# A change to a kernel

A Trainium2 kernel in raw Bass. Each change is traced through the code before it is run; then its result is given, and at the end why.

## The kernel

This version passes the check below. Parts that the changes do not touch are left out, as marked.

~~~python
from contextlib import ExitStack
import concourse.bass as bass
from concourse import mybir
F32 = mybir.dt.float32
F16 = mybir.dt.float16
BF16 = mybir.dt.bfloat16
I32 = mybir.dt.int32
ALU = mybir.AluOpType
ACT = mybir.ActivationFunctionType
AX_X = mybir.AxisListType.X
# ... lines 11 to 20 stand in the diff
LN_EPS = 1e-5
BN_EPS = 1e-5
def gnn_resnorm_kernel(nc, x, src, dst, edge_attr, etype, norm, weight, w_comp, bias0,
                       eps, w1, b1, gamma, beta, w2, b2, out):
    N, F = x.shape
    E = src.shape[0]
    B = weight.shape[0]
    R = w_comp.shape[0]
# ... lines 29 to 34 stand in the diff
    GROUPS = T // GROUP
    NP = N + WIN - 1
    WIDE = 125
# ... lines 38 to 43 left out
    PQ = 13
    PIECES = TQ // PQ
    assert TQ % PQ == 0 and PIECES == 8 and GROUP <= PQ and PQ * 4 * B <= 512 and PQ >= GROUP
    HIGHS = -(-N // P)
    KEYS = HIGHS * WIN
    FAR = 4096.0
    PAIRS = GROUPS // PAIR
# ... lines 51 to 56 stand in the diff
    relations = nc.dram_tensor("relations", (4, TQ, P), F16, kind="Internal").ap()
    adjacency = nc.dram_tensor("adjacency", (P, PAIRS, HIGHS * SPREAD), F16, kind="Internal").ap()
    x1_table = nc.dram_tensor("x1_table", (N, F), F32, kind="Internal").ap()
    with ExitStack() as ctx:
        def sb(name, shape, dt=F32):
            return ctx.enter_context(nc.sbuf_tensor(name, shape, dt))
        def sem(name):
            return ctx.enter_context(nc.semaphore(name))
        attrs = sb("attrs", [P, 2 * GROUP, F])
        weighted = sb("weighted", [P, 2, GROUP, B, WIN])
        weighted_flat = weighted[:, :, :, :, :].rearrange("p s t b n -> p (s t b n)")
        rows_a = attrs[0:TQ, :, :].rearrange("p (i q) f -> p i q f", q=4)
# ... lines 69 to 82 stand in the diff
        coef_flat = coef[:, :, :].rearrange("p t b -> p (t b)")
        adj_flat = sb("adj_flat", [P, max(2 * HIGHS * SPREAD, 4 * PQ * P + 2 * T)], F16)
        adj_ring = adj_flat[:, 0:2 * HIGHS * SPREAD].rearrange("p (s n) -> p s n", s=2)
        assert B * WIDE <= B * F
        dst_t = adj_flat[:, 4 * PQ * P:4 * PQ * P + 2 * T].bitcast(F32)
# ... lines 88 to 93 stand in the diff
        comp_diag = sb("comp_diag", [P, 4, B])
        comp_left = sb("comp_left", [P, 4, B])
        comp_parts = sb("comp_parts", [P, 3, 4 * B], BF16)
        ident = sb("ident", [P, P])
        ident16 = sb("ident16", [P, P], F16)
        iota_key = sb("iota_key", [P, KEYS], F16)
# ... lines 100 to 117 left out
        eps_col = sb("eps_col", [P, 1])
# ... lines 119 to 125 stand in the diff
        src_slots = sb("src_slots", [P, RING * GROUP], I32)
        hot = sb("hot", [P, 2, GROUP, WIN])
        wide_hot_sb = weighted_flat[:, B * F + 2 * H:B * F + 2 * H + WIDE]
# ... lines 129 to 150 left out
        ln_std = sb("ln_std", [P, 2, CT])
# ... lines 152 to 166 stand in the diff
        norm_in = sem("norm_in")
# ... lines 168 to 172 left out
        cols_ready = sem("cols_ready")
        rows_ready = sem("rows_ready")
        comp_split = sem("comp_split")
        src_turned = sem("src_turned")
# ... lines 177 to 183 stand in the diff
        relations_out = sem("relations_out")
        etype_in = [sem(f"etype_in{i}") for i in range(4)]
        hot_built = sem("hot_built")
# ... lines 187 to 204 stand in the diff
        parts_step = sem("parts_step")
# ... lines 206 to 210 left out
        wide_slot = [sem(f"wide_slot{r}") for r in range(2)]
# ... lines 212 to 247 left out
        def wait_alone(engine, semaphore, value):
            engine.wait_ge(semaphore, value)
            engine.sem_inc(passed, 1)
        def read_flag(engine, which):
            engine.wait_ge(flag_ready, 1)
            return nc.values_load(wide_flag[0:1, 0:1], engines=(which,), min_val=0, max_val=1,
                                  skip_runtime_bounds_check_because="a comparison's result")
        def chunk_pipeline(engine, *stages, order=None):
            def step(k, s):
                for lag in order or range(len(stages)):
                    stage = stages[lag]
                    if stage is None or isinstance(k, int) and not 0 <= k - lag <= CHUNKS:
                        continue
                    rest = isinstance(k, int) and k - lag == CHUNKS
                    stage(k - lag, (s - lag) % 2, REST if rest else CHUNK)
# ... lines 263 to 277 left out
        attr_tiles = edge_attr[0:(T - 1) * P, :].rearrange("(t p) f -> p t f", p=P)
        last_edges = slice(E - P, E)
        @block.sync
        def _(sp):
# ... lines 282 to 291 stand in the diff
            load_rows(etype_rows, etype, etype_rows_in)
# ... lines 293 to 297 left out
            sp.dma_start(x_table[full:N, F:ROW], ident16[0:N - full, :].bitcast(F32)).then_inc(table_ready, 16)
# ... lines 299 to 303 left out
            with sp.Fori(0, PIECES // 4) as i:
                for s in range(4):
                    wait_alone(sp, hot_built, i * 4 + s + 1)
                    for q in range(4):
                        sp.dma_start(etype_bc[32 * q:32 * q + 32, s, :],
                                     relations[q, bass.ds((i * 4 + s) * PQ, PQ), :].rearrange("t e -> (t e)")
# ... lines 310 to 341 stand in the diff
                    wait_alone(sp, nbr_mm, b + 1)
                    sp.dma_start(adj_blocks[s].rearrange("p g h n -> p (g h n)"),
                                 adjacency[:, bass.ds(b * BLOCK, BLOCK), :].rearrange("p g n -> p (g n)")
                                 ).then_inc(adj_in[s], 16)
                load_block(0, 0)
            with sp.Else():
                def load_attr(t, rows):
                    wait_alone(sp, wide_tile[0], t + 1)
                    sp.dma_start(attrs[:, 0, :], rows).then_inc(wide_attr, 16)
# ... lines 351 to 393 left out
        def _(pool):
            nc.gpsimd.memset(ident[:, :], 0.0).then_inc(const_ready, 1)
# ... lines 396 to 400 left out
            nc.gpsimd.iota(iota_win[:, :], [[1, WIN]], base=0, channel_multiplier=0, **IMPRECISE).then_inc(const_ready, 1)
# ... lines 402 to 408 left out
            pool.wait_ge(const_ready, 10)
# ... lines 410 to 432 stand in the diff
                        pool.wait_ge(x1_out[1], 16 * (CHUNKS // 2 + 1))
                        pool.wait_ge(parts_ready, CHUNKS + 1)
                    with pool.Fori(0, T) as t:
                        wait_alone(pool, wide_slot[r], t + 1)
                        pool.indirect_dma_start(
                            gathered[:, 0, 0:table.shape[1]], None, table[:, :],
                            bass.IndirectOffsetOnAxis(src_slots[:, 0:1], 0)).then_inc(wide_gather[r], 16)
        @block.scalar
        def _(act):
            act.sem_inc(agg_relu, 2)
            act.sem_inc(out_ready, 2 * CT)
            act.sem_inc(x1_t_ready, 2)
            act.sem_inc(hidden_ready, 4)
            act.dma_start(x_table[:, 0:F], x[:, :]).then_inc(table_ready, 16)
            act.wait_ge(comp_zeroed, 1)
            for q in range(4):
# ... lines 449 to 461 stand in the diff
            act.dma_start(bias0_col[:, :], bias0.rearrange("(p a) -> p a", a=1)).then_inc(weights_in, 16)
            act.dma_start(b2_col[:, :], b2.rearrange("(p a) -> p a", a=1)).then_inc(weights_in, 16)
            for col, vec in ((b1_col, b1), (gamma_col, gamma), (beta_col, beta)):
# ... lines 465 to 469 left out
            def load_weights():
                act.dma_start(w_base, weight.rearrange("b i o -> i b o")).then_inc(weights_in, 16)
                act.dma_start(w1_sb, w1[:, :]).then_inc(weights_in, 16)
                act.dma_start(w2_sb, w2.rearrange("(j p) o -> p j o", p=P)).then_inc(weights_in, 16)
            def zero_adjacency(s, j):
# ... lines 475 to 516 stand in the diff
                load_weights()
# ... lines 518 to 529 left out
            def keep_x1(k, s, n):
                act.wait_ge(x1_turned, k + 3)
                nc.scalar.activation(x1_t[:, span(k, n)], psum[:, 4 + s, 0:n], ACT.Copy).then_inc(x1_t_ready, 1)
# ... lines 533 to 559 left out
        @block.tensor
# ... lines 561 to 582 stand in the diff
            turn(rel_rows, 1)
            turn(dstf_rows, 2)
            turn(key_rows, 3).then_inc(turned, 1)
            def coefficient_products(m, s):
                pe.wait_ge(hot_built, m + 5)
                pe.wait_ge(coef_ready, m + 1)
                for j in range(PQ):
                    for part in range(3):
                        last = nc.tensor.matmul(psum[:, 6 + s % 2, j * 4 * B:(j + 1) * 4 * B],
                                                etype_hot[:, s, j * P:(j + 1) * P], comp_parts[:, part, :],
                                                start=(part == 0), stop=(part == 2))
                last.then_inc(coef_mm, 1)
# ... lines 595 to 597 left out
            with pe.Fori(0, PIECES // 4) as i:
                for s in range(4):
                    coefficient_products(i * 4 + s, s)
# ... lines 601 to 641 stand in the diff
                    pe.wait_ge(x1_t_ready, k + 1)
                    for i, rows in tiles_of(REST if k == CHUNKS else CHUNK):
                        for c in range(3):
                            last = nc.tensor.matmul(psum[:, 4 + k % 2, i * P:i * P + rows],
                                                    x1_parts[0:rows, k * CT + i, c, :], ident16[0:rows, 0:rows],
                                                    start=(c == 0), stop=(c == 2))
                    last.then_inc(x1_turned, 1)
            def neighbours():
                def block_sums(i, b, s, first=False):
                    pe.wait_ge(adj_in[s], i * 16 + 16)
                    pe.wait_ge(nbr_added, b * BLOCK + BLOCK + 1)
# ... lines 653 to 655 left out
                    for h in range(HIGHS):
                        if first and h >= (CHUNKS - 2) * CT and h % CT == 0:
                            pe.wait_ge(parts_ready, h // CT + 1)
                        for c in range(3):
                            last = nc.tensor.matmul(psum[:, s, 0:BLOCK * SPREAD], x1_parts[:, h, c, :],
                                                    adj_blocks[s][:, :, h, :], start=(h + c == 0),
                                                    stop=(h == HIGHS - 1 and c == 2))
                    last.then_inc(nbr_mm, 1)
# ... lines 664 to 713 left out
            def turn_x1(k, s, n):
# ... lines 715 to 720 left out
                last.then_inc(x1_turned, 1)
# ... lines 722 to 724 left out
            def into_hidden(k, s, n):
                pe.wait_ge(hidden_ready, k * 2 + 2)
                for j in range(2):
                    last = nc.tensor.matmul(psum[:, 2 * s + j, 0:n], w1_sb[:, j * P:(j + 1) * P],
                                            sums[:, B, span(k, n)], start=True, stop=True)
                last.then_inc(hidden_mm, 1)
# ... lines 731 to 733 left out
            def into_out(k, s, n):
                pe.wait_ge(relu_ready, k * 2 + 2)
                pe.wait_ge(out_t_ready, k + 1)
                for j in range(2):
                    last = nc.tensor.matmul(psum[:, s, 0:n], w2_sb[:, j, :], relu_stage[:, s, j, 0:n],
                                            start=(j == 0), stop=(j == 1))
                last.then_inc(out_mm, 1)
# ... lines 741 to 746 left out
        def _(dve):
            steps = [0]
            def link(instruction):
                steps[0] += 1
                instruction.then_inc(prep, 1)
# ... lines 752 to 759 stand in the diff
            dve.sem_inc(wide_tile[0], 1)
            dve.sem_inc(wide_tile[1], 1)
            dve.sem_inc(x1_ready, 2 * CT)
            dve.sem_inc(res_ready[0], 2)
            dve.sem_inc(out_t_ready, 2)
# ... lines 765 to 768 left out
            link(nc.vector.tensor_scalar(comp_parts[:, 0, :], comp, 1.0, None, ALU.mult))
            link(nc.vector.tensor_tensor(comp_rest, comp, comp_parts[:, 0, :], ALU.subtract))
# ... lines 771 to 791 stand in the diff
                nc.vector.tensor_scalar(etype_hot[:, s, :], etype_bc[:, s, :], relation_col[:, 0:1], None,
                                        ALU.is_equal).then_inc(hot_built, 1)
# ... lines 794 to 812 stand in the diff
                relation_hot(0, s, s)
            dve.wait_ge(relations_out, 16)
# ... lines 815 to 835 stand in the diff
                nc.vector.tensor_copy(dst_t[:, :], psum[:, 2, 0:T])
                dve.wait_ge(const_ready, 13)
                link(nc.vector.tensor_scalar(own_col[:, :], iota_col[:, :], float(P - FRESH), None, ALU.is_ge))
                last_cols = [cols[:, T - 1:T] for cols in (rel_t, key_t, dst_t)]
                for last_col in last_cols:
                    last = nc.vector.tensor_scalar(last_col, last_col, FAR, own_col[:, 0:1], ALU.add, ALU.mult)
                link(last)
                for last_col in last_cols:
                    last = nc.vector.tensor_scalar(last_col, last_col, -FAR, None, ALU.add)
# ... lines 845 to 847 left out
            for s in range(4):
# ... lines 849 to 852 left out
                if s == 1:
                    dve.wait_ge(coef_ready, 4)
                    for g in range(2):
                        places_hot(g, g)
                        weight_hot(g, g)
            for s in range(4):
                coefficients(4 + s, s)
# ... lines 860 to 906 stand in the diff
                    for j in range(BLOCK):
                        window = sums_flat[:, bass.ds(firsts[j] + B * NP, SPREAD)]
                        dve.wait_ge(nbr_added, b * BLOCK + 2 * BLOCK + 1 + j)
                        nc.vector.tensor_tensor(window, psum[:, s, j * SPREAD:(j + 1) * SPREAD], window,
                                                ALU.add).then_inc(nbr_added, 1)
# ... lines 912 to 915 left out
                dve.wait_ge(nbr_added, PAIRS + 2 * BLOCK + 1)
            def edge_round(r):
# ... lines 918 to 922 left out
                with dve.Else():
                    adds = 2 if r == 0 else 1
                    with dve.Fori(0, T) as t:
                        with dve.Fori(0, WIDES) as w:
                            j = t * WIDES + w
                            dve.wait_ge(wide_add[r], j * adds + 1)
                            nc.vector.tensor_scalar(wide_hot_sb[:, :], iota_wide[:, :], wide_starts[:, bass.ds(w, 1)],
                                                    dst_t[:, bass.ds(t, 1)], ALU.add, ALU.is_equal).then_inc(wide_hot[r], 1)
                            if r == 0:
                                dve.wait_ge(wide_hot[r], j + 1)
                                nc.vector.tensor_tensor(
                                    wide_weighted[:, :, :], wide_hot_sb[:, :].unsqueeze(1).to_broadcast([P, B, WIDE]),
                                    coef[:, bass.ds(t, 1), :].rearrange("p t b -> p (t b)").unsqueeze(2)
                                    .to_broadcast([P, B, WIDE]), ALU.mult).then_inc(wide_select, 1)
# ... lines 937 to 1056 left out
~~~

## The check

Each version is built for the chip and then run in the instruction-level simulator with its race detector on. The run must end, and the outputs must be finite and agree with the reference within bounds. A version can fail by a data race, a semaphore race, a deadlock, NaN or inf, wrong values, a read of memory that it has not written, or a refusal by the build. The simulator fills memory that was never written with NaN and refuses most reads of bytes that still belong to an earlier tile.

## Change 1, to the kernel above

~~~diff
--- before.py
+++ after.py
@@ -11,10 +11,13 @@
 AX_XY = mybir.AxisListType.XY
 ENGINE = mybir.EngineType
 P = 128
-WIN = 16
+WIN = 20
 GROUP = 8
+UNIT = 2
 RING = 4
 PAIR = 2
+KEYRING = 4
+SLOTS = 4
 SPREAD = 144
 BLOCK = 2
 CHUNK = 512
@@ -29,6 +32,8 @@
     H = w1.shape[1]
     assert F == P and H == 2 * P and R == 32
     T = -(-E // P)
+    U = T // UNIT
+    GU = GROUP // UNIT
     FRESH = E - (T - 1) * P
     TQ = T // 4
     assert T == 4 * TQ and T % (GROUP * RING) == 0 and 0 < FRESH <= P
@@ -51,6 +56,9 @@
     BLOCKS = PAIRS // BLOCK
     ROW = F + P // 2
     assert PAIR * GROUP * P <= 2048 and KEYS <= 512 and FAR > KEYS and BLOCKS % 2 == 1
+    PU = PAIR * GU
+    RU = RING * GU
+    assert T == U * UNIT and 4 % UNIT == 0
     assert GROUPS == PAIR * PAIRS and PAIRS == BLOCK * BLOCKS and RING == PAIR * BLOCK and BLOCK * SPREAD <= 512
     assert HIGHS * SPREAD % GROUP == 0
     x_table = nc.dram_tensor("x_table", (N, ROW), F32, kind="Internal").ap()
@@ -69,14 +77,14 @@
         rows_b = weighted_flat[0:TQ, :].rearrange("p (i q f) -> p i q f", q=4, f=F)
         src_rows, high_rows, dst_rows = rows_a[:, 0].bitcast(I32), rows_a[:, 1].bitcast(I32), rows_a[:, 2].bitcast(I32)
         srcf_rows, dstf_rows, rel_rows, norm_rows, key_rows = rows_a[:, 3], rows_b[:, 0], rows_b[:, 1], rows_b[:, 2], rows_b[:, 3]
-        base_col = sb("base_col", [TQ, 4])
-        high_col = sb("high_col", [TQ, 4])
-        span_col = sb("span_col", [TQ, 4])
-        src_t = sb("src_t", [P, T])
+        base_col = sb("base_col", [TQ, 2])
+        high_col = sb("high_col", [TQ, 2])
+        src_i = sb("src_i", [P, T], I32)
         rel_t = sb("rel_t", [P, T])
         norm_t = sb("norm_t", [P, T])
         key_t = sb("key_t", [P, T])
-        base_row = sb("base_row", [1, GROUPS, 2 * GROUP], I32)
+        base_row = sb("base_row", [1, GROUPS, 2, GU], I32)
+        extremes = sb("extremes", [1, 8])
         flags = sb("flags", [1, 8])
         wide_flag = sb("wide_flag", [1, 1], I32)
         coef = sb("coef", [P, T, B])
@@ -88,6 +96,8 @@
         etype_bc = adj_flat[:, 0:4 * PQ * P].rearrange("p (s e) -> p s e", s=4)
         etype_rows = coef_flat[0:TQ, 0:4 * P].bitcast(I32).rearrange("p (q e) -> p q e", q=4)
         etype16_rows = coef_flat[0:TQ, 4 * P:6 * P].bitcast(F16).rearrange("p (q e) -> p q e", q=4)
+        high_row, unit_row, step_row = (coef_flat[0:1, (8 + 2 * i) * P:(8 + 2 * i) * P + U] for i in range(3))
+        assert U <= 2 * P
         etype_hot_flat = sb("etype_hot", [P, 2 * PQ * P])
         etype_hot = etype_hot_flat[:, :].bitcast(BF16).rearrange("p (s e) -> p s e", s=4)
         relation_col = sb("relation_col", [P, 1])
@@ -119,7 +129,7 @@
         one_eps = sb("one_eps", [P, 1])
         sums_flat = sb("sums_flat", [P, (B + 1) * NP + SPREAD])
         sums = sums_flat[:, 0:(B + 1) * NP].rearrange("p (b n) -> p b n", n=NP)
-        key_hot = etype_hot_flat[:, 0:GROUP * KEYS].bitcast(F16).rearrange("p (s t n) -> p s t n", s=2, n=KEYS)
+        key_hot = etype_hot_flat[:, 0:KEYRING * UNIT * KEYS // 2].bitcast(F16).rearrange("p (s t n) -> p s t n", t=UNIT, n=KEYS)
         x1_t = etype_hot_flat[:, 0:N]
         gathered = sb("gathered", [P, RING * GROUP, ROW])
         gathered_flat = gathered[:, :, :].rearrange("p t f -> p (t f)")
@@ -152,15 +162,16 @@
         ln_rstd = sb("ln_rstd", [P, 2, CT])
         ln_shift = sb("ln_shift", [P, 2, CT])
         psum = ctx.enter_context(nc.psum_tensor("psum", [P, 8, 512], F32))
-        def tile_psum(slot, i):
-            c = (i % 3) * (B + 1) * WIN
-            return psum[:, 3 * slot + i // 3, c:c + (B + 1) * WIN].rearrange("p (b n) -> p b n", n=WIN)
+        def unit_psum(u):
+            return psum[:, u % SLOTS, 0:(B + 1) * WIN].rearrange("p (b n) -> p b n", n=WIN)
         def wide_psum(b):
             return psum[:, b // 4, (b % 4) * WIDE:(b % 4 + 1) * WIDE]
-        count_stage = norm_t[:, 0:KEYS].bitcast(F16).rearrange("p (s h n) -> p s h n", s=2, n=WIN)
-        assert KEYS <= T
-        def adj_psum(j):
-            return psum[:, 6 + j % 2, 0:KEYS]
+        def adj_psum(u):
+            return psum[:, 4 + u % SLOTS, 0:KEYS]
+        def adj_counts(u):
+            return adj_psum(u).rearrange("p (h n) -> p h n", n=WIN)
+        def pair_counts(p):
+            return adj_ring[:, p % 2, :].rearrange("p (h n) -> p h n", n=SPREAD)
         const_ready = sem("const_ready")
         src_in = sem("src_in")
         rows_in = sem("rows_in")
@@ -177,7 +188,7 @@
         cols_turned = sem("cols_turned")
         turned = sem("turned")
         norm_turned = sem("norm_turned")
-        src_t_ready = sem("src_t_ready")
+        src_i_ready = sem("src_i_ready")
         flag_ready = sem("flag_ready")
         etype_rows_in = sem("etype_rows_in")
         etype16_ready = sem("etype16_ready")
@@ -187,18 +198,17 @@
         coef_mm = sem("coef_mm")
         coef_ready = sem("coef_ready")
         zeroed = sem("zeroed")
-        slots_ready = sem("slots_ready")
-        gather_in = [sem(f"gather_in{i}") for i in range(RING)]
+        gather_in = [sem(f"gather_in{i}") for i in range(RU)]
         attrs_in = [sem(f"attrs_in{i}") for i in range(2)]
         hot_ready = sem("hot_ready")
         select_ready = sem("select_ready")
-        tile_mm = sem("tile_mm")
+        counts_mm = sem("counts_mm")
         sums_mm = sem("sums_mm")
         added = sem("added")
-        key_ready = sem("key_ready")
+        keys_ready = sem("keys_ready")
         adj_zeroed = sem("adj_zeroed")
-        adj_copied = sem("adj_copied")
-        adj_added = sem("adj_added")
+        counts_copied = sem("counts_copied")
+        counts_added = sem("counts_added")
         adj_out = [sem(f"adj_out{i}") for i in range(2)]
         table_ready = sem("table_ready")
         ident_ready = sem("ident_ready")
@@ -282,10 +292,10 @@
             for s in range(2):
                 sp.sem_inc(x1_out[s], 16)
             def load_rows(rows, ap, signal):
-                sp.dma_start(rows[:, 0:3, :],
-                             ap[0:3 * TQ * P].rearrange("(q t e) -> t q e", t=TQ, e=P)).then_inc(signal, 16)
-                sp.dma_start(rows[0:TQ - 1, 3, :],
-                             ap[3 * TQ * P:(T - 1) * P].rearrange("(t e) -> t e", e=P)).then_inc(signal, 16)
+                sp.dma_start(rows[0:TQ - 1, :, :],
+                             ap[0:(T - 4) * P].rearrange("(t q e) -> t q e", q=4, e=P)).then_inc(signal, 16)
+                sp.dma_start(rows[TQ - 1:TQ, 0:3, :],
+                             ap[(T - 4) * P:(T - 1) * P].rearrange("(t q e) -> t q e", q=3, e=P)).then_inc(signal, 16)
                 sp.dma_start(rows[TQ - 1:TQ, 3, :],
                              ap[last_edges].rearrange("(t e) -> t e", e=P)).then_inc(signal, 16)
             load_rows(src_rows, src, src_in)
@@ -310,32 +320,27 @@
                                      .partition_broadcast(32)).then_inc(etype_in[s], 16)
             wide = read_flag(sp, ENGINE.SP)
             with sp.If(wide < 1):
-                def load_attrs(g, s, last, first=False):
-                    if not first:
-                        wait_alone(sp, sums_mm, g - 1)
-                    lo = s % 2 * GROUP
+                def load_attrs(g):
+                    if g >= 2:
+                        sp.wait_ge(sums_mm, (g - 1) * GU)
+                    lo = g % 2 * GROUP
+                    last = g + 1 == GROUPS
                     sp.dma_start(attrs[:, lo:lo + GROUP - 1, :],
-                                 attr_tiles[:, bass.ds(g * GROUP, GROUP - 1), :]).then_inc(attrs_in[s % 2], 16)
+                                 attr_tiles[:, g * GROUP:g * GROUP + GROUP - 1, :]).then_inc(attrs_in[g % 2], 16)
                     sp.dma_start(attrs[:, lo + GROUP - 1, :],
                                  edge_attr[last_edges, :] if last else
-                                 edge_attr[bass.ds((g * GROUP + GROUP - 1) * P, P), :]).then_inc(attrs_in[s % 2], 16)
-                def store_adjacency(i, s):
-                    wait_alone(sp, adj_added, (i * RING + s) * GROUP + GROUP + 2)
-                    sp.dma_start(adjacency[:, bass.ds(i * BLOCK + s // PAIR, 1), :].rearrange("p g n -> p (g n)"),
-                                 adj_ring[:, s // PAIR, :]).then_inc(adj_out[s // PAIR], 16)
-                load_attrs(0, 0, False, first=True)
-                load_attrs(1, 1, False, first=True)
-                with sp.Fori(0, GROUPS // RING - 1) as i:
-                    for s in range(RING):
-                        load_attrs(i * RING + s + 2, s, False)
-                        if s % PAIR == PAIR - 1:
-                            store_adjacency(i, s)
-                for s in range(RING):
-                    g = GROUPS - RING + s
+                                 edge_attr[(g * GROUP + GROUP - 1) * P:(g + 1) * GROUP * P, :]).then_inc(attrs_in[g % 2], 16)
+                def store_adjacency(p):
+                    sp.wait_ge(counts_added, p * (PU - 1) + PU - 1)
+                    sp.dma_start(adjacency[:, p:p + 1, :].rearrange("p g n -> p (g n)"),
+                                 adj_ring[:, p % 2, :]).then_inc(adj_out[p % 2], 16)
+                load_attrs(0)
+                load_attrs(1)
+                for g in range(GROUPS):
                     if g + 2 < GROUPS:
-                        load_attrs(g + 2, s, g + 3 == GROUPS)
-                    if s % PAIR == PAIR - 1:
-                        store_adjacency(GROUPS // RING - 1, s)
+                        load_attrs(g + 2)
+                    if g % PAIR == PAIR - 1:
+                        store_adjacency(g // PAIR)
                 for s in range(2):
                     sp.wait_ge(adj_out[s], 16 * (GROUPS // RING))
                 def load_block(b, s):
@@ -410,23 +415,24 @@
             nc.gpsimd.iota(iota_key[:, :], [[1, KEYS]], base=0, channel_multiplier=0, **IMPRECISE).then_inc(const_ready, 1)
             nc.gpsimd.memset(zero_col[:, :], 0.0).then_inc(const_ready, 1)
             nc.gpsimd.memset(ln_eps_col[:, :], LN_EPS).then_inc(const_ready, 1)
-            def gather_group(g, s):
-                wait_alone(pool, slots_ready, g + 1)
-                for j in range(s * GROUP, (s + 1) * GROUP):
+            def gather_unit(u):
+                if u >= RU:
+                    pool.wait_ge(counts_mm, u - RU + 1)
+                for t in range(u * UNIT, (u + 1) * UNIT):
                     pool.indirect_dma_start(
-                        gathered[:, j, :], None, x_table[:, :],
-                        bass.IndirectOffsetOnAxis(src_slots[:, j:j + 1], 0)).then_inc(gather_in[s], 16)
+                        gathered[:, t % (RING * GROUP), :], None, x_table[:, :],
+                        bass.IndirectOffsetOnAxis(src_i[:, t:t + 1], 0)).then_inc(gather_in[u % RU], 16)
+            pool.wait_ge(src_i_ready, 1)
             pool.wait_ge(table_ready, 48)
-            for s in range(RING):
-                gather_group(s, s)
+            for u in range(RU):
+                gather_unit(u)
             wide = read_flag(pool, ENGINE.Pool)
             with pool.If(wide < 1):
-                with pool.Fori(1, GROUPS // RING) as i:
-                    for s in range(RING):
-                        gather_group(i * RING + s, s)
+                for u in range(RU, U):
+                    gather_unit(u)
             with pool.Else():
-                for s in range(RING):
-                    pool.wait_ge(gather_in[s], 16 * GROUP)
+                for s in range(RU):
+                    pool.wait_ge(gather_in[s], 16 * UNIT)
                 for r, table in enumerate((x_table, x1_table)):
                     if r == 1:
                         pool.wait_ge(x1_out[0], 16 * (CHUNKS // 2 + 2))
@@ -449,13 +455,6 @@
                 act.dma_start(comp_diag[32 * q:32 * q + 32, q, :], w_comp[:, :]).then_inc(comp_in, 16)
             act.wait_ge(const_ready, 2)
             nc.scalar.activation(ident16[:, :], ident[:, :], ACT.Copy).then_inc(ident_ready, 1)
-            def copy_slots(g, s):
-                act.wait_ge(tile_mm, g * GROUP + GROUP)
-                nc.scalar.activation(src_slots[:, s * GROUP:(s + 1) * GROUP],
-                                     src_t[:, bass.ds(g * GROUP, GROUP)], ACT.Copy).then_inc(slots_ready, 1)
-            act.wait_ge(src_t_ready, 1)
-            for s in range(RING):
-                copy_slots(s, s)
             act.wait_ge(const_ready, 13)
             nc.scalar.activation(sums_flat[:, :], zero_col[:, 0:1].to_broadcast([P, (B + 1) * NP + SPREAD]),
                                  ACT.Copy).then_inc(zeroed, 1)
@@ -475,42 +474,44 @@
                 size = HIGHS * SPREAD // GROUP
                 nc.scalar.activation(adj_ring[:, s, j * size:(j + 1) * size], zero_col[:, 0:1].to_broadcast([P, size]),
                                      ACT.Copy).then_inc(adj_zeroed, 1)
-            def count_step(i, s, zeroes, slots):
-                g = i * RING + s
-                zeroes = zeroes and s % PAIR == PAIR - 1
-                slot = (s + 1) // PAIR % 2
-                if zeroes and not (isinstance(i, int) and g < PAIR):
-                    act.wait_ge(adj_out[slot], i * 16 + (16 if slot == 0 else 0))
-                for j in range(GROUP):
-                    act.wait_ge(tile_mm, (g + RING) * GROUP + j + 1)
-                    act.wait_ge(adj_added, g * GROUP + j + 1)
-                    nc.scalar.activation(count_stage[:, j % 2, :, :], adj_psum(j).rearrange("p (h n) -> p h n", n=WIN),
-                                         ACT.Copy).then_inc(adj_copied, 1)
-                    if zeroes:
-                        zero_adjacency(slot, j)
-                if slots:
-                    copy_slots(g + RING, s)
+            def copy_counts(u):
+                p, j = u // PU, u % PU
+                if u % GU == 0:
+                    offsets = nc.values_load_multi_w_load_instructions(
+                        base_row[0:1, u // GU, 1, :], engines=(ENGINE.Activation,), min_val=0, max_val=SPREAD - WIN,
+                        skip_runtime_bounds_check_because="the flag says so")[1]
+                    places[:] = offsets
+                counts, target = adj_counts(u), pair_counts(p)
+                if j == 0:
+                    act.wait_ge(adj_zeroed, (p + 1) * GROUP)
+                act.wait_ge(counts_mm, u + 1)
+                if j == 0:
+                    nc.scalar.activation(target[:, :, 0:WIN], counts, ACT.Copy).then_inc(counts_copied, 1)
+                else:
+                    nc.scalar.activation(target[:, :, bass.ds(places[u % GU] + 1, WIN - 1)], counts[:, :, 1:WIN],
+                                         ACT.Copy).then_inc(counts_copied, 1)
+            places = [None] * GU
             with act.If(wide < 1):
-                act.sem_inc(adj_copied, 2)
                 act.wait_ge(coef_ready, PIECES + 2)
                 for j in range(GROUP):
                     zero_adjacency(0, j)
-                for s in range(RING):
-                    count_step(0, s, True, True)
-                with act.Fori(1, GROUPS // RING - 1) as i:
-                    for s in range(RING):
-                        count_step(i, s, True, True)
-                act.wait_ge(select_ready, GROUPS - RING)
-                load_weights()
-                for s in range(RING):
-                    count_step(GROUPS // RING - 1, s, s < PAIR, False)
+                for u in range(U):
+                    p, j = u // PU, u % PU
+                    copy_counts(u)
+                    if p + 1 < PAIRS:
+                        if j == 0 and p >= 1:
+                            act.wait_ge(adj_out[(p + 1) % 2], 16 * ((p + 1) // 2))
+                        zero_adjacency((p + 1) % 2, j)
+                    if u == U - RU:
+                        act.wait_ge(select_ready, GROUPS - RING)
+                        load_weights()
             def wide_slots(r):
                 with act.If(wide > 0):
-                    for s in range(RING):
-                        act.wait_ge(gather_in[s], 16 * GROUP)
+                    for s in range(RU):
+                        act.wait_ge(gather_in[s], 16 * UNIT)
                     with act.Fori(0, T) as t:
                         act.wait_ge(wide_tile[r], t + 1)
-                        nc.scalar.activation(src_slots[:, 0:1], src_t[:, bass.ds(t, 1)], ACT.Copy).then_inc(wide_slot[r], 1)
+                        nc.scalar.activation(src_slots[:, 0:1], src_i[:, bass.ds(t, 1)], ACT.Copy).then_inc(wide_slot[r], 1)
             wide_slots(0)
             with act.If(wide > 0):
                 act.wait_ge(round_done[0], 1)
@@ -561,22 +562,23 @@
         def _(pe):
             pe.sem_inc(x1_turned, 2)
             pe.sem_inc(coef_mm, 4)
-            pe.sem_inc(tile_mm, RING * GROUP)
             pe.sem_inc(nbr_mm, 2)
             pe.sem_inc(agg_turned, 2)
             pe.sem_inc(out_mm, 2)
             pe.sem_inc(out_turned, 2)
             def turn(rows, bank):
+                turned_rows = psum[:, bank, 0:T].rearrange("p (t q) -> p q t", q=4)
                 for q in range(4):
-                    last = nc.tensor.transpose(psum[:, bank, q * TQ:(q + 1) * TQ], rows[:, q, :], ident[0:TQ, 0:TQ])
+                    last = nc.tensor.transpose(turned_rows[:, q, :], rows[:, q, :], ident[0:TQ, 0:TQ])
                 return last
             pe.wait_ge(const_ready, 2)
             pe.wait_ge(srcf_ready, 1)
             turn(srcf_rows, 0).then_inc(src_turned, 1)
             pe.wait_ge(cols_ready, 1)
-            for bank, col in ((4, base_col), (5, span_col)):
-                for q in range(4):
-                    last = nc.tensor.matmul(psum[0:1, bank, q * TQ:(q + 1) * TQ], col[:, q:q + 1],
+            for bank, col in ((4, base_col), (5, high_col)):
+                unit_rows = psum[0:1, bank, 0:U].rearrange("p (t h) -> p h t", h=2)
+                for h in range(2):
+                    last = nc.tensor.matmul(unit_rows[:, h, :], col[:, h:h + 1],
                                             ident[0:TQ, 0:TQ], start=True, stop=True)
             last.then_inc(cols_turned, 1)
             pe.wait_ge(rows_ready, 1)
@@ -601,41 +603,37 @@
             wide = read_flag(pe, ENGINE.PE)
             def narrow_sums():
                 pe.wait_ge(coef_ready, PIECES + 2)
-                def sums_start(i, s):
-                    g = i * RING + s
-                    turns, s = (i, s) if s < RING else (i + 1, 0)
-                    pe.wait_ge(gather_in[s], turns * 16 * GROUP + 16 * GROUP)
-                    pe.wait_ge(attrs_in[s % 2], turns * 64 + s // 2 * 32 + 32)
-                    pe.wait_ge(select_ready, g + 1)
-                    pe.wait_ge(added, g * GROUP + GROUP + 1)
-                def sums_of_tile(s, j):
-                    s = s % RING
-                    ps = tile_psum(s % 2, j)
-                    nc.tensor.matmul(ps[:, 0:B, :], gathered[:, s * GROUP + j, 0:F], weighted[:, s % 2, j, :, :],
-                                     start=True, stop=True)
-                    last = nc.tensor.matmul(ps[:, B, :], attrs[:, s % 2 * GROUP + j, :], hot[:, s % 2, j, :],
-                                            start=True, stop=True)
-                    if j == GROUP - 1:
-                        last.then_inc(sums_mm, 1)
-                def step(i, s, more):
-                    g = i * RING + s
-                    if more:
-                        sums_start(i, s + 1)
-                    for j in range(GROUP):
-                        if more:
-                            sums_of_tile(s + 1, j)
-                        pe.wait_ge(key_ready, g * GROUP + j + 1)
-                        pe.wait_ge(adj_copied, g * GROUP + j + 1)
-                        nc.tensor.matmul(adj_psum(j), gathered[:, s * GROUP + j, F:ROW].bitcast(F16),
-                                         key_hot[:, s % 2, j, :], start=True, stop=True).then_inc(tile_mm, 1)
-                sums_start(0, 0)
-                for j in range(GROUP):
-                    sums_of_tile(0, j)
-                with pe.Fori(0, GROUPS // RING - 1) as i:
-                    for s in range(RING):
-                        step(i, s, True)
-                for s in range(RING):
-                    step(GROUPS // RING - 1, s, s < RING - 1)
+                def sums_of_unit(u):
+                    g, s = u // GU, u // GU % 2
+                    pe.wait_ge(gather_in[u % RU], (u // RU + 1) * 16 * UNIT)
+                    if u % GU == 0:
+                        pe.wait_ge(attrs_in[s], (g // 2 + 1) * 32)
+                        pe.wait_ge(select_ready, g + 1)
+                    if u >= SLOTS:
+                        pe.wait_ge(added, u - SLOTS + 1)
+                    ps = unit_psum(u)
+                    for i in range(UNIT):
+                        nc.tensor.matmul(ps[:, 0:B, :], gathered[:, (u * UNIT + i) % (RING * GROUP), 0:F],
+                                         weighted[:, s, (u * UNIT + i) % GROUP, :, :],
+                                         start=(i == 0), stop=(i == UNIT - 1))
+                    for i in range(UNIT):
+                        j = (u * UNIT + i) % GROUP
+                        last = nc.tensor.matmul(ps[:, B, :], attrs[:, s * GROUP + j, :], hot[:, s, j, :],
+                                                start=(i == 0), stop=(i == UNIT - 1))
+                    last.then_inc(sums_mm, 1)
+                def counts_of_unit(u):
+                    pe.wait_ge(keys_ready, (u + 1) * UNIT)
+                    if u >= SLOTS:
+                        v = u - SLOTS
+                        pe.wait_ge(counts_copied, v + 1)
+                        pe.wait_ge(counts_added, v - v // PU)
+                    for i in range(UNIT):
+                        last = nc.tensor.matmul(adj_psum(u), gathered[:, (u * UNIT + i) % (RING * GROUP), F:ROW].bitcast(F16),
+                                                key_hot[:, u % KEYRING, i, :], start=(i == 0), stop=(i == UNIT - 1))
+                    last.then_inc(counts_mm, 1)
+                for u in range(U):
+                    sums_of_unit(u)
+                    counts_of_unit(u)
             def turn_late_x1():
                 for k in range(CHUNKS - 2, CHUNKS + 1):
                     pe.wait_ge(parts_ready, k + 1)
@@ -752,8 +750,6 @@
                 dve.wait_ge(prep, steps[0])
             dve.sem_inc(hot_built, 4)
             dve.sem_inc(coef_ready, 2)
-            dve.sem_inc(added, 2 * GROUP + 1)
-            dve.sem_inc(adj_added, 2)
             dve.sem_inc(nbr_added, 2 * BLOCK + 1)
             dve.sem_inc(wide_add[0], 1)
             dve.sem_inc(wide_add[1], 1)
@@ -771,21 +767,20 @@
             link(nc.vector.tensor_scalar(comp_parts[:, 1, :], comp_rest, 1.0, None, ALU.mult))
             nc.vector.tensor_tensor(comp_parts[:, 2, :], comp_rest, comp_parts[:, 1, :], ALU.subtract).then_inc(comp_split, 1)
             dve.wait_ge(src_turned, 1)
-            nc.vector.tensor_copy(src_t[:, :], psum[:, 0, 0:T]).then_inc(src_t_ready, 1)
+            nc.vector.tensor_copy(src_i[:, :], psum[:, 0, 0:T]).then_inc(src_i_ready, 1)
             dve.wait_ge(etype_rows_in, 16 * 3)
             nc.vector.tensor_copy(etype16_rows[:, :, :], etype_rows[:, :, :]).then_inc(etype16_ready, 1)
             dve.wait_ge(rows_in, 16 * 3)
             link(nc.vector.tensor_copy(dstf_rows[:, :, :], dst_rows[:, :, :]))
-            nc.vector.tensor_reduce(base_col[:, :], dstf_rows[:, :, :], AX_X, ALU.min)
-            link(nc.vector.tensor_reduce(high_col[:, :], dstf_rows[:, :, :], AX_X, ALU.max))
-            nc.vector.tensor_tensor(span_col[:, :], high_col[:, :], base_col[:, :], ALU.subtract).then_inc(cols_ready, 1)
+            by_unit = lambda rows: rows.rearrange("p (h i) e -> p h (i e)", h=2)
+            nc.vector.tensor_reduce(high_col[:, :], by_unit(dstf_rows), AX_X, ALU.max)
+            nc.vector.tensor_reduce(base_col[:, :], by_unit(dstf_rows), AX_X, ALU.min).then_inc(cols_ready, 1)
+            dve.wait_ge(cols_ready, 1)
             nc.vector.tensor_scalar(high_rows, src_rows, P.bit_length() - 1, None, ALU.logical_shift_right)
-            link(nc.vector.tensor_tensor(rel_rows, dstf_rows[:, :, :],
-                                         base_col[:, :].unsqueeze(2).to_broadcast([TQ, 4, P]), ALU.subtract))
+            link(nc.vector.tensor_tensor(by_unit(rel_rows), by_unit(dstf_rows),
+                                         base_col[:, :].unsqueeze(2).to_broadcast([TQ, 2, UNIT * P]), ALU.subtract))
             nc.vector.scalar_tensor_tensor(key_rows, high_rows, float(WIN), rel_rows, ALU.mult,
                                            ALU.add).then_inc(rows_ready, 1)
-            coef_view = coef[:, :, :].rearrange("p (q t) b -> p t q b", q=4)
-            norm_view = norm_t[:, :].rearrange("p (q t) -> p t q", q=4)
             def relation_hot(i, m, s):
                 dve.wait_ge(etype_in[s], i * 64 + 64)
                 dve.wait_ge(coef_mm, m + 1)
@@ -794,19 +789,19 @@
             def coefficients(m, s):
                 dve.wait_ge(coef_mm, m + 5)
                 nc.vector.tensor_tensor(
-                    coef_view[:, bass.ds(m * PQ, PQ), :, :],
-                    psum[:, 6 + s % 2, 0:PQ * 4 * B].rearrange("p (t q b) -> p t q b", q=4, b=B),
-                    norm_view[:, bass.ds(m * PQ, PQ), :].unsqueeze(3).to_broadcast([P, PQ, 4, B]),
+                    coef[:, m * PQ * 4:(m + 1) * PQ * 4, :],
+                    psum[:, 6 + s % 2, 0:PQ * 4 * B].rearrange("p (t b) -> p t b", b=B),
+                    norm_t[:, m * PQ * 4:(m + 1) * PQ * 4].unsqueeze(2).to_broadcast([P, PQ * 4, B]),
                     ALU.mult).then_inc(coef_ready, 1)
             def places_hot(g, s):
                 nc.vector.tensor_tensor(
-                    hot[:, s % 2, :, :], rel_t[:, bass.ds(g * GROUP, GROUP)].unsqueeze(2).to_broadcast([P, GROUP, WIN]),
+                    hot[:, s % 2, :, :], rel_t[:, g * GROUP:(g + 1) * GROUP].unsqueeze(2).to_broadcast([P, GROUP, WIN]),
                     iota_win[:, :].unsqueeze(1).to_broadcast([P, GROUP, WIN]), ALU.is_equal).then_inc(hot_ready, 1)
             def weight_hot(g, s):
                 dve.wait_ge(hot_ready, g + 1)
                 nc.vector.tensor_tensor(
                     weighted[:, s % 2, :, :, :], hot[:, s % 2, :, :].unsqueeze(2).to_broadcast([P, GROUP, B, WIN]),
-                    coef[:, bass.ds(g * GROUP, GROUP), :].unsqueeze(3).to_broadcast([P, GROUP, B, WIN]),
+                    coef[:, g * GROUP:(g + 1) * GROUP, :].unsqueeze(3).to_broadcast([P, GROUP, B, WIN]),
                     ALU.mult).then_inc(select_ready, 1)
             dve.wait_ge(const_ready, 10)
             for s in range(2):
@@ -815,21 +810,30 @@
             dve.wait_ge(norm_turned, 1)
             nc.vector.tensor_copy(norm_t[:, :], psum[:, 0, 0:T])
             dve.wait_ge(cols_turned, 1)
-            base_psum = psum[0:1, 4, 0:T].rearrange("p (g j) -> p g j", j=GROUP)
-            behind = base_row[:, :, GROUP:2 * GROUP]
-            link(nc.vector.tensor_copy(base_row[:, :, 0:GROUP], base_psum))
-            nc.vector.tensor_reduce(flags[:, 0:1], psum[0:1, 5, 0:T], AX_X, ALU.max)
-            by_pair = lambda ap: ap.rearrange("p (g h) j -> p g h j", h=PAIR)
-            link(nc.vector.tensor_tensor(by_pair(behind), by_pair(base_psum),
-                                         by_pair(base_row[:, :, :])[:, :, 0:1, 0:1].to_broadcast([1, PAIRS, PAIR, GROUP]),
-                                         ALU.subtract))
-            nc.vector.tensor_reduce(flags[:, 1:2], behind.rearrange("p g j -> p g j"), AX_XY, ALU.max)
-            link(nc.vector.tensor_reduce(flags[:, 2:3], behind, AX_XY, ALU.min))
-            nc.vector.tensor_scalar(flags[:, 4:5], flags[:, 0:1], float(WIN), None, ALU.is_ge)
-            nc.vector.tensor_scalar(flags[:, 5:6], flags[:, 1:2], float(SPREAD - WIN + 1), None, ALU.is_ge)
-            link(nc.vector.tensor_scalar(flags[:, 6:7], flags[:, 2:3], 0.0, None, ALU.is_lt))
+            nc.vector.tensor_copy(unit_row[:, :], psum[0:1, 4, 0:U])
+            link(nc.vector.tensor_copy(high_row[:, :], psum[0:1, 5, 0:U]))
+            unit_bases = unit_row[:, :].rearrange("p (g j) -> p g j", j=GU)
+            in_pairs = lambda ap: ap.rearrange("p (g h) j -> p g h j", h=PAIR)
+            ahead, behind = base_row[:, :, 0, :], base_row[:, :, 1, :]
+            nc.vector.tensor_copy(ahead, unit_bases)
+            nc.vector.tensor_tensor(in_pairs(behind), in_pairs(unit_bases),
+                                    in_pairs(unit_bases)[:, :, 0:1, 0:1].to_broadcast([1, PAIRS, PAIR, GU]),
+                                    ALU.subtract)
+            link(nc.vector.tensor_tensor(step_row[:, :], high_row[:, :], unit_row[:, :], ALU.subtract))
+            nc.vector.tensor_reduce(extremes[:, 0:1], step_row[:, :], AX_X, ALU.max)
+            nc.vector.tensor_reduce(extremes[:, 1:2], behind, AX_XY, ALU.max)
+            link(nc.vector.tensor_reduce(extremes[:, 2:3], behind, AX_XY, ALU.min))
+            link(nc.vector.tensor_tensor(step_row[:, 0:U - 1], unit_row[:, 1:U], unit_row[:, 0:U - 1], ALU.subtract))
+            link(nc.vector.tensor_reduce(extremes[:, 3:4], step_row[:, 0:U - 1], AX_X, ALU.max))
+            link(nc.vector.tensor_tensor(step_row[:, 0:U - 1], unit_row[:, 1:U], high_row[:, 0:U - 1], ALU.subtract))
+            link(nc.vector.tensor_reduce(extremes[:, 4:5], step_row[:, 0:U - 1], AX_X, ALU.min))
+            nc.vector.tensor_scalar(flags[:, 0:1], extremes[:, 0:1], float(WIN), None, ALU.is_ge)
+            nc.vector.tensor_scalar(flags[:, 1:2], extremes[:, 1:2], float(SPREAD - WIN + 1), None, ALU.is_ge)
+            nc.vector.tensor_scalar(flags[:, 2:3], extremes[:, 2:3], 0.0, None, ALU.is_lt)
+            nc.vector.tensor_scalar(flags[:, 3:4], extremes[:, 3:4], float(WIN), None, ALU.is_ge)
+            link(nc.vector.tensor_scalar(flags[:, 4:5], extremes[:, 4:5], 0.0, None, ALU.is_lt))
             dve.wait_ge(turned, 1)
-            nc.vector.tensor_reduce(wide_flag[:, :], flags[:, 4:7], AX_X, ALU.max).then_inc(flag_ready, 1)
+            nc.vector.tensor_reduce(wide_flag[:, :], flags[:, 0:5], AX_X, ALU.max).then_inc(flag_ready, 1)
             def columns():
                 nc.vector.tensor_copy(rel_t[:, :], psum[:, 1, 0:T])
                 nc.vector.tensor_copy(key_t[:, :], psum[:, 3, 0:T])
@@ -860,47 +864,45 @@
             dve.wait_ge(coef_ready, PIECES + 2)
             dve.wait_ge(zeroed, 1)
             wide = read_flag(dve, ENGINE.DVE)
-            def keys_hot(g, s, j):
-                nc.vector.tensor_scalar(key_hot[:, s % 2, j, :], iota_key[:, :], key_t[:, bass.ds(g * GROUP + j, 1)],
-                                        None, ALU.is_equal).then_inc(key_ready, 1)
-            def step(i, s, select_more, keys_more):
-                g = i * RING + s
-                def places(lo, most, why):
-                    return nc.values_load_multi_w_load_instructions(
-                        base_row[0:1, bass.ds(g, 1), lo:lo + GROUP].rearrange("p g j -> p (g j)"),
-                        engines=(ENGINE.DVE,), min_val=0, max_val=most, skip_runtime_bounds_check_because=why)[1]
-                bases = places(0, N - 1, "bases are node numbers")
-                offsets = places(GROUP, SPREAD - WIN, "the flag says so")
-                dve.wait_ge(sums_mm, g + 1)
-                if select_more:
-                    places_hot(g + 2, s)
-                for j in range(GROUP):
-                    window = sums[:, :, bass.ds(bases[j], WIN)]
-                    counts = adj_ring[:, s // PAIR, :].rearrange("p (h n) -> p h n", n=SPREAD)[:, :, bass.ds(offsets[j], WIN)]
-                    dve.wait_ge(added, (g + 2) * GROUP + j + 1)
-                    nc.vector.tensor_tensor(window, tile_psum(s % 2, j), window, ALU.add).then_inc(added, 1)
-                    if keys_more:
-                        keys_hot(g + 1, s + 1, j)
-                    if j == 0:
-                        dve.wait_ge(adj_zeroed, (i * BLOCK + s // PAIR + 1) * GROUP)
-                    dve.wait_ge(adj_copied, g * GROUP + j + 3)
-                    dve.wait_ge(adj_added, g * GROUP + j + 2)
-                    nc.vector.tensor_tensor(counts, count_stage[:, j % 2, :, :], counts, ALU.add).then_inc(adj_added, 1)
-                    if select_more and j == 0:
-                        weight_hot(g + 2, s)
+            def keys_hot(u):
+                if u >= KEYRING:
+                    dve.wait_ge(counts_mm, u - KEYRING + 1)
+                for i in range(UNIT):
+                    t = u * UNIT + i
+                    nc.vector.tensor_scalar(key_hot[:, u % KEYRING, i, :], iota_key[:, :], key_t[:, t:t + 1],
+                                            None, ALU.is_equal).then_inc(keys_ready, 1)
             def narrow_sums():
-                for j in range(GROUP):
-                    keys_hot(0, 0, j)
-                with dve.Fori(0, GROUPS // RING - 1) as i:
-                    for s in range(RING):
-                        step(i, s, True, True)
-                for s in range(RING):
-                    step(GROUPS // RING - 1, s, s < RING - 2, s < RING - 1)
-                dve.wait_ge(added, T + 2 * GROUP + 1)
+                for u in range(KEYRING - 1):
+                    keys_hot(u)
+                for u in range(U):
+                    g, p, k = u // GU, u // PU, u % GU
+                    if k == 0:
+                        places = nc.values_load_multi_w_load_instructions(
+                            base_row[0:1, g, :, :].rearrange("p h j -> p (h j)"), engines=(ENGINE.DVE,), min_val=0,
+                            max_val=N - 1, skip_runtime_bounds_check_because="bases are node numbers")[1]
+                        shares = [nc.s_assert_within(place, 0, SPREAD - WIN, skip_runtime_bounds_check_because=
+                                                     "the flag says so") for place in places[GU:2 * GU]]
+                    dve.wait_ge(sums_mm, u + 1)
+                    window = sums[:, :, bass.ds(places[k], WIN)]
+                    if u:
+                        dve.wait_ge(added, u)
+                    nc.vector.tensor_tensor(window, unit_psum(u), window, ALU.add).then_inc(added, 1)
+                    if k == GU - 1 and g + 2 < GROUPS:
+                        places_hot(g + 2, g)
+                        weight_hot(g + 2, g)
+                    if u + KEYRING - 1 < U:
+                        keys_hot(u + KEYRING - 1)
+                    if u % PU:
+                        dve.wait_ge(counts_copied, u + 1)
+                        if u % PU > 1:
+                            dve.wait_ge(counts_added, u - 1 - u // PU)
+                        shared = pair_counts(p)[:, :, bass.ds(shares[k], 1)]
+                        nc.vector.tensor_tensor(shared, adj_counts(u)[:, :, 0:1], shared, ALU.add).then_inc(counts_added, 1)
+                dve.wait_ge(added, U)
             def neighbours():
                 def block(b, s):
                     firsts = nc.values_load_multi_w_load_instructions(
-                        base_row[0:1, :, :].rearrange("p (g h) j -> p g (h j)", h=PAIR)[:, bass.ds(b * BLOCK, BLOCK), 0],
+                        base_row[0:1, :, 0, :].rearrange("p (g h) j -> p g h j", h=PAIR)[:, bass.ds(b * BLOCK, BLOCK), 0, 0],
                         engines=(ENGINE.DVE,), min_val=0,
                         max_val=N - 1, skip_runtime_bounds_check_because="bases are node numbers")[1]
                     dve.wait_ge(nbr_mm, b + 3)
~~~

### Trace

1. Hunks in order.
- Constants: WIN 16 to 20, UNIT 2, KEYRING 4, SLOTS 4. U, GU, PU and RU are new.
- SBUF: base_col/high_col have 2 columns, src_t becomes src_i (I32), base_row is [1, GROUPS, 2, GU], extremes is new, and high_row/unit_row/step_row lie in coef_flat. key_hot becomes a ring of 4.
- PSUM: sums in banks 0-3, counts in banks 4-7. count_stage goes.
- Semaphores: counts_mm, keys_ready, counts_copied, counts_added and src_i_ready replace older ones; gather_in has 16 members.
- SP: row loads interleave tiles by q; attribute loads and adjacency stores are unrolled.
- Pool gathers per unit from src_i. ACT copies counts into adj_ring. PE accumulates two tiles per unit. DVE changes columns, flags and the main loop.

2. Sizes. TQ = 8*13 = 104, T = 416, GROUPS = 52, PAIRS = 26, U = 208, GU = 4, PU = 8, RU = 16. `52*B <= 512` gives B <= 9. `rows_b` at the old WIN has 256*B columns in whole 512s and uses index 3, so B = 8. Now 2560 columns give i = 5, which is whole. key_hot takes 4*KEYS of 3328 words. step_row ends at 1536+208 = 1744 of 3328. A sums unit takes 9*20 = 180 of 512 words. `KEYS <= 512` needs HIGHS <= 25; N is not printed. SBUF grows by 2048 (weighted), 256 (hot), 144 (sums) and small iotas, and base_row shrinks by 1664. The total cannot be formed.

3. Is the new tile order consistent? load_rows puts tile 4t+q in rows[t, q]; three DMAs give 48, as the waits expect. `turn` writes q at stride 4, so column 4t+q is tile 4t+q. The output is fp32, so the Trainium skill's two-slot rule for narrow transposes does not apply. Coefficient columns arrive as (t, q, b), so `coef[:, m*PQ*4:...]` is natural order, and so is norm_t.

4. Column statistics. by_unit merges contiguous 2x128 into unit rows. The wait on cols_ready orders base_col before rel_rows. On PE, `unit_rows[:, h, :]` takes 104 products at stride 2, giving U = 208. Each start clears bits only, so bank data stays. DVE copies both rows, links, then writes ahead and behind before the linked step_row. Every reduction has a link between it and its source. base_row is therefore complete before flag_ready.

5. Is the scratch in coef overwritten too early? etype data end at column 768 and the rows begin at 1024. The printed coefficients run on DVE after the links. No overlap remains live.

6. Gathers. Unit u adds 32 to gather_in[u%16]; PE waits (u//16+1)*32. u = 16 waits counts_mm 1, u = 207 waits 192. Counts follow sums on PE, and the skill says matmuls complete in program order, so the slot is free. At most one turn is in flight per semaphore.

7. Attributes. Group g adds 32 to attrs_in[g%2]; PE waits (g//2+1)*32. Group 2 loads after sums_mm 4, group 51 after 200: exactly the units of groups 0 and 49.

8. PE and PSUM. u = 4 waits added 1, counts_copied 1 and counts_added 0 (unit 0 has no add). u = 12: v = 8 waits copied 9, added 7. u = 207: v = 203 waits 204 and 203-25 = 178, which is 204 units less 26 first units. DVE reads a count bank only after counts_copied u+1, so ACT and DVE do not collide there. The two start groups in a sums bank are sequential: the second clears only bits, after the first has finished adding.

9. Keys and selections. keys_hot(u+3) waits counts_mm u, so unit u-1, whose slot it takes, is done. keys_ready (u+1)*2 matches two increments per unit. places_hot(g+2) runs at k = 3 after sums_mm of the group's last unit, so hot and weighted are free.

10. Does the adjacency come out right? Unit 0 of a pair copies columns 0..19. A later unit overwrites place+1..place+19 and adds column place. The flag requires base(u+1) >= high(u), so earlier counts lie at or before place; overwritten columns hold zeros. Largest end: 124+1+19 = 144, inside SPREAD. Last-tile duplicates share a unit with tile T-2, so they break no boundary.

11. Are ACT and DVE unordered on the same bytes? The add of u touches place(u), and ACT's copy u+1 starts at place(u+1)+1, which is greater. They are disjoint. The add of u waits counts_copied u+1, and counts_added u-1-u//8 (u = 2: 1; u = 10: 8), so the earlier add has landed.

12. Do overlapping ACT copies u and u+1 race? No wait on counts_copied stands between them. Both only write, on one engine, and the skill calls ScalarE strict FIFO; it warns of same-engine reads after writes and names no fault for writes in order. This stays a residual risk.

13. Zeroing and stores. Eight zeros precede, then one per unit: pair p waits (p+1)*8. Zeroing for p+1 waits adj_out 16*((p+1)//2); p = 1 waits 16 on slot 0, the store of pair 0. Stores wait 7(p+1), and the last add covers the last copy. The final count is 13 per slot = 16*(52//4).

14. Cycle? ACT at u = 8p waits for store p-1, which needs sums_mm 8p and counts_added 7p. Neither needs ACT beyond copy 8p-1, so nothing closes a circle.

15. The end. `dve.wait_ge(added, U)` does not cover the last add from bank 7. SP's stores do before adj_in, and blocks use banks 0 and 1. Any later users of bank 7 would stand in left-out lines, and the placement of w_base against src_i is left out. The neighbours' firsts index [.., 0, 0] picks each pair's first base.

16. Forecast: no printed line breaks. The riskiest new access is ACT's copy beside DVE's shared-column add in adj_ring, closed by `places[u % GU] + 1` with the base-versus-high flag. The remaining doubt lies in back-to-back ACT writes, the uncovered last add, and space. A pass is the likelier result.

Verdict before the run: it passes the check (chance of passing: 68 in 100).

### Result

The version failed with a data race.

~~~text
RaceCondition: Single-core race (core 0)
WRITE(adj_flat) without proper synchronization with prior op WRITE(adj_flat) which is Activation instruction #25, but this WRITE is only synchronized with Activation instructions through #24.
Prior Instruction I-2192 : ACT Activation wait:S[counts_mm]>=1 out=[dt.float16@adj_flat_set:[[7488, 128], [144, 25], [1, 20]]] in=[dt.float32@psum_set+2048:[[4096, 128], [1, 500]], 0, 1, 0] func=ActivationFunctionType.Copy  update:S[counts_copied]++1
Current Instruction I-2201 : ACT Activation out=[dt.float16@adj_flat_set:R[Activation_tmp_2199][[7488, 128], [144, 25], [1, 19]]] in=[dt.float32@psum_set+2561:[[4096, 128], [20, 25], [1, 19]], 0, 1, 0] func=ActivationFunctionType.Copy  update:S[counts_copied]++1
~~~

## Trying a fix

Step 12 names it: I-2192 is unit 0's copy from bank 4, columns 0..19, and I-2201 unit 1's from bank 5, at its place plus 1. Nothing orders these ACT writes. Copy u must wait for `counts_copied` at u; a pair's first copy already waits for its zeros.

~~~diff
--- before.py
+++ after.py
@@ -489,4 +489,5 @@
                     nc.scalar.activation(target[:, :, 0:WIN], counts, ACT.Copy).then_inc(counts_copied, 1)
                 else:
+                    act.wait_ge(counts_copied, u)
                     nc.scalar.activation(target[:, :, bass.ds(places[u % GU] + 1, WIN - 1)], counts[:, :, 1:WIN],
                                          ACT.Copy).then_inc(counts_copied, 1)
~~~

Copies 0 to u-1 raise `counts_copied` to exactly u, so the wait closes each overlapping pair of writes and cannot deadlock: it looks only at earlier ACT work. It takes no space and no new semaphore. The first race may have hidden others: ACT's copy beside DVE's shared column, whose bytes are disjoint by the flag, or any left-out users of bank 7 and of the weights' space. A pass is likelier. Chance of passing: 76 in 100.

The patched version passed the check.

The run bears out the cause: with one wait added, the check's race is gone and no other shows. The patched version was not run on a chip. The patch cures the fault and gives up the overlap of neighbouring copies within a pair; all else in the change stays. PE could instead wait for the previous copy before it raises `counts_mm`, which would hold back matmuls too.

## Why change 1 failed

The deciding rule comes from the message: an ACT write over bytes that an earlier ACT instruction wrote must be ordered after that write's completion, by a wait of its own or an explicit drain, or through another engine.

Before the change, ACT copied into alternate halves of `count_stage` and waited for `adj_added` before it reused a half. DVE alone added the counts into `adj_ring`, and each add waited for the one before it.

On a chip the effect is unclear and not run. The PSUM page calls ScalarE's queue strict FIFO, and the ScalarE page says back-to-back ACTIVATEs overlap by about 93 ns. If the earlier copy's zeros landed later, they would erase counts.

The trace in hindsight. Step 12 asked the right question and then closed it as a residual risk because "the skill calls ScalarE strict FIFO". That assumes queue order has the earlier write complete before the later one starts, and takes the absence of a named write-after-write fault as permission.

The same function showed otherwise. `act.wait_ge(adj_zeroed, (p + 1) * GROUP)` makes ACT wait for increments that ACT's own zeroing raises, before it writes over those zeros. The Vector engine page also warns that same-engine order without a semaphore gave stale reads, which is a neighbouring case and not a pair of writes.

Step 10's claim that overwritten columns "hold zeros" is true, but its result also needs the copies to land in order, which step 10 did not say. Step 11 checked ACT against DVE and its counts hold. Step 16's "no printed line breaks" carries the error of step 12 forward, and it names as the riskiest the access that step 11 had shown to be disjoint; the patched version passes with that access unchanged. Step 2 could not fix HIGHS; the message's 25 spreads and 500 columns give HIGHS 25 and KEYS 500.

To carry over. When writes of ACT overlap, as when direct copies replace read-add updates, check that each is ordered after the completion of the earlier writes that it overlaps, directly or through another engine's wait. ScalarE's strict FIFO queue does not meet the race detector's demand for that order.
